# Two-slot down-projection output in PSUM, with its evacuation moved to the head of the next tile and the planner's clock adjusted

A Trainium2 kernel in raw Bass, reviewed for correctness before it was run.

## The reference

~~~python
import numpy as np
import jax
import jax.numpy as jnp
def _softmax(x, axis=-1):
    return jax.nn.softmax(x, axis=axis)
def _gelu(x):
    return jax.nn.gelu(x, approximate=True)
def _silu(x):
    return jax.nn.silu(x)
def _sigmoid(x):
    return jax.nn.sigmoid(x)
def _layernorm(x, axis=-1, eps=1e-05):
    m = jnp.mean(x, axis=axis, keepdims=True)
    v = jnp.var(x, axis=axis, keepdims=True)
    return (x - m) / jnp.sqrt(v + eps)
def _scatter_add(tgt, idx, src, axis=0):
    return tgt.at[idx].add(src)
def _segment_sum(src, seg, n):
    return jax.ops.segment_sum(src, seg, n)
kernel_name = 'mk_macaron_d1_jaxref_r8_cd50b3'
def setup_inputs(seed: int=0):
    np.random.seed(seed)
    _w = jnp.asarray
    def _L0_attn_setup():
        import jax, jax.numpy as jnp
        import numpy as np
        B, S, D = (4, 256, 128)
        def _wkv(k, v, time_decay, u):
            w = -jnp.exp(time_decay)
            b, s, d = k.shape
            aa = jnp.zeros((b, d), k.dtype)
            bb = jnp.zeros((b, d), k.dtype)
            pp = jnp.full((b, d), -1e+30, k.dtype)
            def step(carry, kv):
                aa, bb, pp = carry
                kk, vv = kv
                ww = u + kk
                p = jnp.maximum(pp, ww)
                e1 = jnp.exp(pp - p)
                e2 = jnp.exp(ww - p)
                out = (e1 * aa + e2 * vv) / (e1 * bb + e2)
                ww2 = w + pp
                p2 = jnp.maximum(ww2, kk)
                e1b = jnp.exp(ww2 - p2)
                e2b = jnp.exp(kk - p2)
                return ((e1b * aa + e2b * vv, e1b * bb + e2b, p2), out)
            _, outs = jax.lax.scan(step, (aa, bb, pp), (k.transpose(1, 0, 2), v.transpose(1, 0, 2)))
            return outs.transpose(1, 0, 2)
        key = jax.random.key(seed)
        ks = jax.random.split(key, 10)
        s = 0.02
        return {'x': jax.random.normal(ks[0], (B, S, D), jnp.float32), 'time_mix_k': jax.random.uniform(ks[1], (1, 1, D), jnp.float32), 'time_mix_v': jax.random.uniform(ks[2], (1, 1, D), jnp.float32), 'time_mix_r': jax.random.uniform(ks[3], (1, 1, D), jnp.float32), 'time_decay': jax.random.normal(ks[4], (D,), jnp.float32) * 0.1, 'time_first': jax.random.normal(ks[5], (D,), jnp.float32) * 0.1, 'Wk': jax.random.normal(ks[6], (D, D), jnp.float32) * s, 'Wv': jax.random.normal(ks[7], (D, D), jnp.float32) * s, 'Wr': jax.random.normal(ks[8], (D, D), jnp.float32) * s, 'Wo': jax.random.normal(ks[9], (D, D), jnp.float32) * s}
    _L0_attn_in = _L0_attn_setup()
    def _L0_ffn_setup():
        import jax, jax.numpy as jnp
        import numpy as np
        TOP_K = 2
        key = jax.random.key(seed)
        ks = jax.random.split(key, 5)
        B, T, D, F, E = (4, 256, 128, 512, 8)
        s = 0.02
        return {'x': jax.random.normal(ks[0], (B, T, D), jnp.float32), 'gate_w': jax.random.normal(ks[1], (D, E), jnp.float32) * s, 'w1': jax.random.normal(ks[2], (E, D, F), jnp.float32) * s, 'w3': jax.random.normal(ks[3], (E, D, F), jnp.float32) * s, 'w2': jax.random.normal(ks[4], (E, F, D), jnp.float32) * s}
    _L0_ffn_in = _L0_ffn_setup()
    _d = {'L0_attn_x': _L0_attn_in['x'], 'L0_attn_time_mix_k': _L0_attn_in['time_mix_k'], 'L0_attn_time_mix_v': _L0_attn_in['time_mix_v'], 'L0_attn_time_mix_r': _L0_attn_in['time_mix_r'], 'L0_attn_time_decay': _L0_attn_in['time_decay'], 'L0_attn_time_first': _L0_attn_in['time_first'], 'L0_attn_Wk': _L0_attn_in['Wk'], 'L0_attn_Wv': _L0_attn_in['Wv'], 'L0_attn_Wr': _L0_attn_in['Wr'], 'L0_attn_Wo': _L0_attn_in['Wo'], 'L0_ffn_gate_w': _L0_ffn_in['gate_w'], 'L0_ffn_w1': _L0_ffn_in['w1'], 'L0_ffn_w3': _L0_ffn_in['w3'], 'L0_ffn_w2': _L0_ffn_in['w2']}
    _x0 = _d['L0_attn_x']
    _d['L0_attn_x'] = jax.random.normal(jax.random.fold_in(jax.random.key(seed), 1), (8, 512, 128), dtype=_x0.dtype)
    del _x0
    return _d
def reference(L0_attn_x, L0_attn_time_mix_k, L0_attn_time_mix_v, L0_attn_time_mix_r, L0_attn_time_decay, L0_attn_time_first, L0_attn_Wk, L0_attn_Wv, L0_attn_Wr, L0_attn_Wo, L0_ffn_gate_w, L0_ffn_w1, L0_ffn_w3, L0_ffn_w2):
    def _L0_attn_ref(x, time_mix_k, time_mix_v, time_mix_r, time_decay, time_first, Wk, Wv, Wr, Wo):
        import jax, jax.numpy as jnp
        import numpy as np
        B, S, D = (4, 256, 128)
        def _wkv(k, v, time_decay, u):
            w = -jnp.exp(time_decay)
            b, s, d = k.shape
            aa = jnp.zeros((b, d), k.dtype)
            bb = jnp.zeros((b, d), k.dtype)
            pp = jnp.full((b, d), -1e+30, k.dtype)
            def step(carry, kv):
                aa, bb, pp = carry
                kk, vv = kv
                ww = u + kk
                p = jnp.maximum(pp, ww)
                e1 = jnp.exp(pp - p)
                e2 = jnp.exp(ww - p)
                out = (e1 * aa + e2 * vv) / (e1 * bb + e2)
                ww2 = w + pp
                p2 = jnp.maximum(ww2, kk)
                e1b = jnp.exp(ww2 - p2)
                e2b = jnp.exp(kk - p2)
                return ((e1b * aa + e2b * vv, e1b * bb + e2b, p2), out)
            _, outs = jax.lax.scan(step, (aa, bb, pp), (k.transpose(1, 0, 2), v.transpose(1, 0, 2)))
            return outs.transpose(1, 0, 2)
        shifted = jnp.concatenate([jnp.zeros_like(x[:, :1, :]), x[:, :-1, :]], axis=1)
        xk = x * time_mix_k + shifted * (1.0 - time_mix_k)
        xv = x * time_mix_v + shifted * (1.0 - time_mix_v)
        xr = x * time_mix_r + shifted * (1.0 - time_mix_r)
        k = jnp.einsum('bsd,ed->bse', xk, Wk)
        v = jnp.einsum('bsd,ed->bse', xv, Wv)
        r = jax.nn.sigmoid(jnp.einsum('bsd,ed->bse', xr, Wr))
        wkv = _wkv(k, v, time_decay, time_first)
        out = jnp.einsum('bsd,ed->bse', r * wkv, Wo)
        return out
    def _L0_ffn_ref(x, gate_w, w1, w3, w2):
        import jax, jax.numpy as jnp
        import numpy as np
        TOP_K = 2
        logits = jnp.einsum('btd,de->bte', x, gate_w)
        probs = jax.nn.softmax(logits, axis=-1)
        expert_weights, expert_indices = jax.lax.top_k(probs, TOP_K)
        expert_weights = expert_weights / expert_weights.sum(-1, keepdims=True)
        E = w1.shape[0]
        out = jnp.zeros_like(x)
        for i in range(E):
            wi = jnp.where(expert_indices == i, expert_weights, 0.0).sum(-1)
            h = jax.nn.silu(jnp.einsum('btd,df->btf', x, w1[i])) * jnp.einsum('btd,df->btf', x, w3[i])
            out = out + jnp.einsum('btf,fd->btd', h, w2[i]) * wi[..., None]
        return out
    x = L0_attn_x
    x = x + 0.5 * _L0_ffn_ref(_layernorm(x, axis=-1), L0_ffn_gate_w, L0_ffn_w1, L0_ffn_w3, L0_ffn_w2)
    x = x + _L0_attn_ref(_layernorm(x, axis=-1), L0_attn_time_mix_k, L0_attn_time_mix_v, L0_attn_time_mix_r, L0_attn_time_decay, L0_attn_time_first, L0_attn_Wk, L0_attn_Wv, L0_attn_Wr, L0_attn_Wo)
    x = x + 0.5 * _L0_ffn_ref(_layernorm(x, axis=-1), L0_ffn_gate_w, L0_ffn_w1, L0_ffn_w3, L0_ffn_w2)
    return x
_drawn_inputs = setup_inputs
def setup_inputs(seed=0):
    import zlib
    import numpy as np
    out = dict(_drawn_inputs(seed))
    spreads = {}
    factors = {'L0_attn_time_mix_k': 8.0,
     'L0_attn_time_mix_v': 8.0,
     'L0_attn_time_mix_r': 8.0,
     'L0_attn_time_decay': 8.0,
     'L0_attn_time_first': 8.0,
     'L0_attn_Wk': 8.0,
     'L0_attn_Wv': 4.048,
     'L0_attn_Wr': 8.0,
     'L0_attn_Wo': 4.162,
     'L0_ffn_gate_w': 7.76,
     'L0_ffn_w1': 6.832,
     'L0_ffn_w3': 6.801,
     'L0_ffn_w2': 6.792}
    for name, (base, spread) in spreads.items():
        noise = np.random.default_rng([zlib.crc32(name.encode()), seed]).standard_normal(out[name].shape)
        drawn = base * np.exp(spread * noise) if base else spread * noise
        out[name] = jnp.asarray(drawn.astype(out[name].dtype))
    for name, factor in factors.items():
        out[name] = (out[name] * factor).astype(out[name].dtype)
    return out
~~~

## The kernel before

This version passed the check below.

Parts that the change does not touch are left out, as marked.

~~~python
from collections import Counter, namedtuple
from contextlib import ExitStack
import concourse.bass as bass
from concourse import mybir
ALU = mybir.AluOpType
ACT = mybir.ActivationFunctionType
AX = mybir.AxisListType
F32 = mybir.dt.float32
F16 = mybir.dt.float16
BF16 = mybir.dt.bfloat16
I32 = mybir.dt.int32
U8 = mybir.dt.uint8
P = 128
B, S, D = 8, 512, 128
E, F, TOPK = 8, 512, 2
FC = F // P
JU = S // P
FIRST = (2, 2, 2, 2)
SECOND = (3, 3, 2)
UNITS = FIRST + SECOND
R1 = len(FIRST)
RUNS = len(UNITS)
SET = tuple(r % R1 for r in range(RUNS))
SETS = max(SET) + 1
U0 = tuple(sum(UNITS[r // R1 * R1:r]) for r in range(RUNS))
UG = max(UNITS)
JG = UG * JU
T = 128
STEPS = tuple((u * S * TOPK + E * (T - 1)) // T for u in UNITS)
SINGLES = E + 1
PAIRS = tuple((n - SINGLES) // 2 for n in STEPS)
NQ = tuple(n + SINGLES for n in PAIRS)
ROWS = tuple(max(STEPS[g::R1]) * T for g in range(SETS))
START = tuple(sum(STEPS[:r]) for r in range(RUNS + 1))
QSTART = tuple(sum(NQ[:r]) for r in range(RUNS + 1))
TILES = START[RUNS]
assert all(n == 2 * p + SINGLES for n, p in zip(STEPS, PAIRS)) and len(SECOND) <= R1
UPW, DNW = 4 * F // 2, FC * D
WORDS = UPW + DNW
EPS = 1e-5
WS = 64.0
MAGIC = 0x5F3759DF
NEG = -1e30
BIG = 3e38
STEEP = 60.0
XSLOTS = 3
SLOTS = 3
YSLOTS = 4
RING = 6
SKEW = 3
NORM = ("stats", "rsqrt", "norm", "hi", "lo", "turn", "xnT", "logits", "keep")
MIX = ("combine", "mstats", "mrsqrt", "mnorm", "hi_m", "lo_m", "turn_m", "xT", "pk", "k", "pv", "v", "peak", "pr", "r",
       "gaps", "exps", "sum_a", "sum_b", "weigh", "divide", "divide2", "att", "out", "add")
CHOOSE = ("pick", "pick2", "count", "place", "place2", "scatter", "tiles", "weights")
FINISH = ("combine", "write")
MIX_DONE = MIX.index("att") + 1
NEEDS = {"turn": ("norm",), "pv": ("xT",), "pr": ("xT",), "peak": ("k",), "gaps": ("peak",), "sum_a": ("exps", "v"),
         "sum_b": ("exps",), "divide": ("weigh", "r"), "scatter": ("place2",), "tiles": ("place2",),
         "weights": ("pick2",)}
HOLDS = [("turn", "A", "xnT"), ("turn_m", "A", "xT"), ("pv", "A", "v"), ("out", "A", "add"), ("count", "A", "place2"),
         ("logits", "B", "keep"), ("pk", "B", "k"), ("pr", "B", "r"), ("count", "B", "place"),
         ("xnT", "xnT", "keep"), ("pick", "routing", "weights"), ("peak", "gaps", "exps"), ("exps", "exps", "weigh"),
         ("sum_a", "sums", "att")]
WORK = {"dve": {"combine": 2.6, "stats": 1.3, "mstats": 1.3, "rsqrt": 2.2, "mrsqrt": 2.2, "lo": 0.7, "lo_m": 0.7,
                "peak": 2.0, "gaps": 1.4, "sum_a": 1.9, "sum_b": 1.9, "weigh": 1.4, "divide": 1.6, "divide2": 1.8,
                "att": 1.6, "add": 0.7, "pick": 1.7, "pick2": 1.8, "place": 2.3, "place2": 2.0, "tiles": 0.9,
                "weights": 0.2},
        "act": {"norm": 1.7, "mnorm": 1.7, "hi": 0.6, "hi_m": 0.6, "xnT": 0.6, "keep": 0.2, "xT": 1.0, "k": 0.6,
                "v": 0.6, "r": 0.6, "exps": 4.3},
        "pe": {"turn": 0.45, "logits": 0.9, "turn_m": 0.85, "pk": 1.3, "pv": 1.3, "pr": 1.3, "count": 0.9, "out": 0.9},
        "sp": {"write": 0.0, "scatter": 0.0}}
ENGINE = {step: eng for eng in WORK for step in WORK[eng]}
UP, TURN, DOWN, COPY_T, COPY_Y, SILU, H = 0.67, 0.055, 0.92, 0.3, 0.28, 0.6, 0.69
HOP, LAND, SEND, LOAD = 0.1, 2.6, 1.1, 2.3
SLIP = {"dve": 7.0, "act": 4.1, "pe": 1.4}
SPACE = 1.5
EARLY = -1
LEAD = 2
def tile_of(t):
    run = max(r for r in range(RUNS) if START[r] <= t)
    i = t - START[run]
    if i < 2 * PAIRS[run]:
        return QSTART[run] + i // 2, i % 2, 2
    return QSTART[run] + i - PAIRS[run], 0, 1
TILE_OF = [tile_of(t) for t in range(TILES)]
FIRST_STEP = [next(t for t in range(TILES) if TILE_OF[t][0] == q) for q in range(QSTART[RUNS])]
def last_step(q):
    return FIRST_STEP[q] + TILE_OF[FIRST_STEP[q]][2] - 1
class Chain:
    def __init__(self, steps, run, unit, due, start, follows=()):
        self.steps, self.run, self.unit, self.due, self.start = steps, run, unit, due, start
        self.follows, self.ends = list(follows), {}
    def next(self):
        return self.steps[len(self.ends)] if len(self.ends) < len(self.steps) else None
    def end(self):
        return self.ends.get(self.steps[-1])
class Clock:
    def __init__(self):
        self.free = dict.fromkeys(("pe", "act", "dve", "sp", "pool"), 0.0)
        self.h, self.y, self.rT, self.turned = {}, {}, {}, {}
        self.rows = {0: 0.0}
        self.turn(0, 0.0)
    def turn(self, q, at):
        run, n = max(r for r in range(RUNS) if QSTART[r] <= q), TILE_OF[FIRST_STEP[q]][2]
        at = max(at, self.rows[run], self.rT.get(q - 1, 0.0))
        at += 2 * n * TURN
        self.free["act"] = self.rT[q] = max(self.free["act"], at + HOP) + n * COPY_T
        return at
    def tile(self, t):
        q, half, _ = TILE_OF[t]
        up1 = max(self.free["pe"], self.rT[q] + HOP, self.h.get(t - 2, 0.0) + HOP) + UP
        turned = self.turn(q + 1, up1) if t + 1 < TILES and TILE_OF[t + 1][1] == 0 else up1
        up3 = turned + UP
        silu = max(self.free["act"], up1 + HOP) + SILU
        self.h[t] = self.free["dve"] = max(self.free["dve"], silu + HOP, up3 + HOP) + H
        self.free["act"], self.free["pe"] = silu, up3
        if t >= SKEW:
            down = max(up3, self.y.get(t - SKEW - 1, 0.0) + HOP) + DOWN
            self.y[t - SKEW] = max(silu, down + HOP) + COPY_Y
            self.free["act"], self.free["pe"] = self.y[t - SKEW], down
def make_plan():
    chains, mixed, gathered = [], {}, {}
    def chain(*args):
        chains.append(Chain(*args))
        return chains[-1]
    def route(run, normed):
        chain(CHOOSE, run, 0, (START[run], 0), 0.0, normed)
    never = 1e9
    route(1, [])
    for run in range(2, R1):
        route(run, [chain(NORM, run, b, (START[run], 1), 0.0) for b in range(UNITS[run])])
    for g in range(R1):
        for b in range(UNITS[g]):
            u = U0[g] + b
            need = next(r for r in range(R1, RUNS) if U0[r] <= u < U0[r] + UNITS[r])
            mixed[u] = gathered[g, b] = chain(MIX, g, b, (START[need], 2 + u), never)
        for run in range(R1, RUNS):
            if U0[run] + UNITS[run] in range(U0[g] + 1, U0[g] + UNITS[g] + 1):
                route(run, [chain(NORM, run, b, (START[run], 1), 0.0, [mixed[U0[run] + b]])
                            for b in range(UNITS[run])])
    for run in range(R1, RUNS - 1):
# ... lines 142 to 157 left out
    clock, transfers, waiting = Clock(), [], []
    free, held, freed = clock.free, {}, {}
    normed = []
    left = {run: UNITS[run] * JU * TOPK for run in range(1, RUNS)}
    def ready(c):
        step, ends = c.next(), c.ends
        lane = [other for other in chains[:chains.index(c)] if other.steps is c.steps]
        if step is None or c.start == never or any(len(other.ends) <= len(ends) for other in lane):
            return None
        times = [c.start] + [ends[need] for need in NEEDS.get(step, c.steps[max(len(ends) - 1, 0):len(ends)])
                             if need in ends]
        if not ends:
            times += [other.end() for other in c.follows]
        if step == "xT":
            times += [other.ends.get("att") for other in lane[:-1]]
        if step == "keep":
            times += [other.ends.get("pick2") for other in chains if other.steps is CHOOSE and other.run < c.run]
        if step in ("norm", "mnorm") and len(normed) >= XSLOTS:
            old = normed[-XSLOTS]
            times.append(old.ends.get("lo_m" if old.steps is MIX else "turn"))
        takes = [what for first, what, _ in HOLDS if first == step]
        frees = [what for _, what, last in HOLDS if last == step]
        times += [freed.get(what, 0.0) if what in frees or held.get(what) is None else None for what in takes]
        if any(t is None for t in times):
            return None
        return max(times) + HOP
    def put(c, tile, at):
        step = c.next()
        eng = ENGINE[step]
        free[eng] = c.ends[step] = max(free[eng], at) + WORK[eng][step]
        plan.append((tile, step, c.run, c.unit))
        if step in ("norm", "mnorm"):
# ... lines 190 to 200 left out
    def send(tile, until):
        while True:
            now = [w for w in waiting if w[1] <= until and not (w[2] == "gather" and any(
                c.next() == "combine" for c in chains if c.unit == w[4][0][0] and gathered.get((c.run, c.unit)) is c
                and c.run < w[3]))]
            at = max([free["pool"]] + [min((w[1] for w in now), default=until)])
            if not now or at >= until:
                return
            due, asked, name, run, many = first = min(now)
            free["pool"] = max(free["pool"], asked) + SPACE
            transfers.append((tile, name, run, *many.pop(0)))
            if name == "scatter":
                left[run] -= 1
                if not left[run]:
                    clock.rows[run] = free["pool"] + LAND + LOAD
            if not many:
                waiting.remove(first)
                if name == "gather":
                    gathered[run, transfers[-1][3]].start = free["pool"] + LAND
    def choose(limits):
        best = None
# ... lines 222 to 236 left out
    for tile in range(TILES):
        clock.tile(tile)
# ... lines 239 to 259 left out
PLAN, TRANSFERS, _ = make_plan()
# ... lines 261 to 263 left out
def run_of(t):
    return max(r for r in range(RUNS) if START[r] <= t)
def wait(eng, sem, value):
    if not isinstance(value, int) or value > 0:
        eng.wait_ge(sem, value)
def in_order(tile, step, before_tiles=None):
    for _, name, run, b in (p for p in PLAN if p[0] == EARLY):
        step(name, run, b)
    if before_tiles:
        before_tiles()
    for t in range(TILES):
        tile(t)
        for _, name, run, b in (p for p in PLAN if p[0] == t):
            step(name, run, b)
def last_steps(step):
    for _, name, run, b in (p for p in PLAN if p[0] == TILES):
        step(name, run, b)
def macaron_kernel(nc, x, channel_vecs, att_w, gate, w1, w3, w2, out):
    with ExitStack() as ctx:
        def sb(name, shape, dt=F32):
            return ctx.enter_context(nc.sbuf_tensor(name, shape, dt))
        def ps(name, shape, dt=F32):
            return ctx.enter_context(nc.psum_tensor(name, shape, dt))
        def sem(name):
            return ctx.enter_context(nc.semaphore(name))
        rows_in = [nc.dram_tensor(f"rows_in{g}", (ROWS[g], 2 * D), F16, kind="Internal").ap() for g in range(SETS)]
        rows_out = [nc.dram_tensor(f"rows_out{g}", (ROWS[g], D), F32, kind="Internal").ap() for g in range(SETS)]
# ... lines 291 to 306 left out
        e_desc = sb("e_desc", [P, JG, E])
        t_iota = sb("t_iota", [P, max(PAIRS + (SINGLES,)), E])
        stats = sb("stats", [P, JU, 6])
        mv = sb("mv", [P, B, JU, 2])
# ... lines 311 to 330 left out
        ne = sb("ne", [P, 5, E])
        tcmp = sb("tcmp", [P, max(NQ), E])
        teid = sb("teid", [P, max(NQ)])
        slotf = sb("slotf", [P, TOPK, JG])
        slot = sb("slot", [P, 2, B * JU], I32)
# ... lines 336 to 338 left out
        rin = sb("rin", [P, SLOTS, 2, 2 * D], F16)
        rT = sb("rT", [P, 2, 2, 2 * T], F16)
        sil = sb("sil", [P, 2, FC * T])
        h = sb("h", [P, RING, FC * T])
        yrow = sb("yrow", [P, YSLOTS, D])
        yg = sb("yg", [P, UG, TOPK, JU, D])
        xT = sb("xT", [P, 2, 2, S + 2], F16)
        kk = sb("kk", [P, 2, S])
        vv = sb("vv", [P, 2, S])
        tr = sb("tr", [P, 2, S])
        stage_w = shared[:].rearrange("p (a k f) -> p a k f", a=2, k=E)
        used = [0]
        def part(cols):
            used[0] += cols
            return shared[:, used[0] - cols:used[0]]
        pp, aa, bb = (part(S + 1) for _ in range(3))
        dd, mn, e1, kv, num, den, tm, att = (part(S) for _ in range(8))
        mxx, e2 = (part(2 * S).rearrange("p (a s) -> p a s", a=2) for _ in range(2))
        pa = [ps(f"pa{q}", [P, FC * T]) for q in range(2)]
        pb = [ps(f"pb{q}", [P, FC * T]) for q in range(2)]
        pT = ps("pT", [P, 2, 2 * T], F16)
        py = ps("py", [P, D])
        bkA = ps("bkA", [P, S])
        bkB = ps("bkB", [P, S])
        s_x = [sem(f"x_in{g}") for g in range(R1)]
        s_gate = sem("gate_in")
        s_vecs = sem("vecs_in")
        s_attw = sem("att_w_in")
        s_stage = [sem(f"stage_in{i}") for i in range(E)]
        s_w2 = sem("w2_in")
        s_zrow = sem("zrow_made")
        s_fill = [sem(f"rows_zeroed{g}") for g in range(SETS)]
        s_rest = [sem(f"more_rows_zeroed{g}") for g in range(SETS)]
        s_const = sem("const_made")
        s_uphi = sem("up_hi_made")
        s_uplo = sem("up_lo_made")
        s_qf = sem("qkv_folded")
        s_qhi = sem("qkv_hi_made")
        s_qlo = sem("qkv_lo_made")
        s_wexp = sem("decay_exp_made")
        s_chain = sem("dve_chain")
        s_rstd = sem("rstd_made")
        s_xn = sem("xn_made")
# ... lines 382 to 399 left out
        s_y = sem("down_done")
        s_yrow = sem("y_copied")
        s_yst = [sem(f"y_stored{i}") for i in range(YSLOTS)]
        s_gat = [sem(f"gathered{b}") for b in range(UG)]
        s_comb = sem("combined")
# ... lines 405 to 411 left out
        A_STEPS = ("turn", "turn_m", "pv", "out", "count")
        B_STEPS = ("logits", "pk", "pr", "count")
        NORMS = ("norm", "mnorm")
        RSQRTS = ("rsqrt", "mrsqrt")
        SPLITS = {"norm": "hi", "mnorm": "hi_m"}
# ... lines 417 to 429 left out
        def _(sp):
# ... lines 431 to 448 left out
            def load(q):
                t = FIRST_STEP[q]
                run, n = run_of(t), TILE_OF[t][2]
                if t == START[run]:
                    sp.wait_ge(s_scat[SET[run]], 16 * TOPK * JU * sum(UNITS[SET[run]:run + 1:R1]))
                wait(sp, s_turn, q - SLOTS + 1)
                at = (t - START[run]) * T
                sp.dma_start(rin[:, q % SLOTS, 0:n, :],
                             rows_in[SET[run]][at:at + n * T, :].rearrange("(n p) c -> p n c", p=P)
                             ).then_inc(s_rin[q % SLOTS], 16)
            def store(t):
                run = run_of(t)
                at = (t - START[run]) * T
                sp.wait_ge(s_yrow, t + 1)
                sp.dma_start(rows_out[SET[run]][at:at + T, :], yrow[:, t % YSLOTS, :]
                             ).then_inc(s_yst[t % YSLOTS], 16)
            def step(name, run, b):
                if name == "write":
# ... lines 467 to 469 left out
            for q in range(SLOTS):
                load(q)
            for t in range(TILES + SKEW + 1):
                if t < TILES and TILE_OF[t][1] == 0 and TILE_OF[t][0] + SLOTS < QSTART[RUNS]:
                    load(TILE_OF[t][0] + SLOTS)
                if t > SKEW:
                    store(t - SKEW - 1)
                for _, name, run, b in (p for p in PLAN if p[0] == t < TILES):
                    step(name, run, b)
            last_steps(step)
            sp.wait_ge(s_out, 16 * B)
        @block.gpsimd
        def _(pool):
# ... lines 483 to 491 left out
            pool.iota(e_desc[:], [[0, JG], [-1, E]], E, 0, allow_small_or_imprecise_dtypes=True).then_inc(s_const, 1)
            pool.iota(t_iota[:], [[1, max(PAIRS + (SINGLES,))], [0, E]], 0, 0, allow_small_or_imprecise_dtypes=True).then_inc(s_const, 1)
            def scatter(run, b, j, c):
                g = SET[run]
                at = (U0[run] + b) * JU + j
                if (b, j, c) == (0, 0, 0):
                    pool.wait_ge(s_slots, run + 1)
                    pool.wait_ge(s_lo, max(count(("lo", "lo_m"), ("lo", run, i)) for i in range(UNITS[run])))
                    pool.wait_ge(s_fill[g], 16)
                    if run >= R1 and ROWS[g] > STEPS[g] * T:
# ... lines 502 to 505 left out
            def gather(run, b, j, c):
                at = (U0[run] + b) * JU + j
                if (b, j, c) == (0, 0, 0):
                    for k in range(YSLOTS):
                        pool.wait_ge(s_yst[k], 16 * len(range(k, START[run + 1], YSLOTS)))
                if (j, c) == (0, 0):
                    before = [p[1:] for p in PLAN if p[1] == "gather" and p[3] == b]
# ... lines 513 to 522 left out
            for gate, name, *one in TRANSFERS:
                wait(pool, s_h, gate)
                if name == "scatter":
                    scatter(*one)
                else:
                    gather(*one)
            for one in every(RUNS - 1, range(UNITS[-1])):
                gather(*one)
        @block.scalar
        def _(act):
            act.wait_ge(s_vecs, 16)
            act.activation(wdec[:, 0:1], vecs[:, 3:4], ACT.Exp).then_inc(s_wexp, 1)
            def split(e):
                act.wait_ge(s_stage[e], 32)
                act.activation(up_w[:, e, 0::2, :], stage_w[:, :, e, :], ACT.Copy, scale=WS).then_inc(s_uphi, 1)
            def split_mix():
                act.wait_ge(s_qf, 1)
                act.activation(qkv_w[:, :, 0, :], qkv_f[:], ACT.Copy, scale=WS).then_inc(s_qhi, 1)
            def copy_T(q):
                n = TILE_OF[FIRST_STEP[q]][2] * T
                act.wait_ge(s_turn, q + 1)
                if q >= 2:
                    act.wait_ge(s_up3, last_step(q - 2) + 1)
                act.activation(rT[:, q % 2, :, 0:n], pT[:, :, 0:n], ACT.Copy).then_inc(s_rT, 1)
            def copy_y(t):
                act.wait_ge(s_y, t + 1)
                wait(act, s_yst[t % YSLOTS], 16 * (t // YSLOTS))
                act.activation(yrow[:, t % YSLOTS, :], py[:], ACT.Copy).then_inc(s_yrow, 1)
            def tile(t):
                if t + 1 < TILES and TILE_OF[t + 1][1] == 0:
                    copy_T(TILE_OF[t + 1][0])
                act.wait_ge(s_up1, t + 1)
                act.activation(sil[:, t % 2, :], pa[t % 2][:], ACT.Silu, scale=1.0 / WS).then_inc(s_sil, 1)
                if t >= SKEW:
                    copy_y(t - SKEW)
            def normalise(name, run, b):
                u, js = units(run, b)
                i, at = count(NORMS, (name, run, b)), xn_slot(name, run, b)
                scale = "mrsqrt" if name == "mnorm" else "rsqrt"
                act.wait_ge(s_rstd, count(RSQRTS, (scale, run, 0 if (scale, run < 2) == ("rsqrt", True) else b)))
                if i > XSLOTS:
                    order = [p[1:] for p in PLAN if p[1] in NORMS]
                    old, orun, ob = order[i - XSLOTS - 1]
                    act.wait_ge(s_lo, count(("lo", "lo_m"), ("lo" if old == "norm" else "lo_m", orun, ob)))
                    if old == "norm":
                        act.wait_ge(s_afull, count(A_STEPS, ("turn", orun, ob)))
                for j in range(JU):
                    ins = act.activation(xn[:, at, j, :], xres[:, js, :][:, j, :], ACT.Identity,
                                         bias=shift[:, u, j:j + 1], scale=rstd[:, u, j:j + 1])
                ins.then_inc(s_xn, 1)
            def step(name, run, b):
                u, js = units(run, b)
                me = (name, run, b)
                if name == "split":
                    split(b)
                if name in NORMS:
                    normalise(name, run, b)
                if name in ("hi", "hi_m"):
                    src = ("norm" if name == "hi" else "mnorm", run, b)
                    act.wait_ge(s_xn, count(NORMS, src))
                    act.activation(parts[:, js, 0:D], xn[:, xn_slot(*src), :, :], ACT.Copy).then_inc(s_hi, 1)
                if name == "xnT":
                    act.wait_ge(s_afull, count(A_STEPS, ("turn", run, b)))
                    wait(act, s_bfull, count(("xnT",), me) and last_logits(run, b))
                    act.activation(xnT[:], bkA[:], ACT.Copy).then_inc(s_aread, 1)
                if name == "keep":
                    act.wait_ge(s_bfull, count(B_STEPS, ("logits", run, b)))
                    wait(act, s_chosen, run)
                    act.activation(logit[:, b * JU:(b + 1) * JU, :],
                                   bkB[:, 0:JU * E].rearrange("p (j e) -> p j e", e=E), ACT.Copy).then_inc(s_bread, 1)
                if name == "count":
                    act.wait_ge(s_chosen, run + 1)
                    jg = JU * UNITS[run]
                    act.activation(ed[:, 0, 0:jg], ed[:, 1, 0:jg], ACT.Tanh, scale=0.5).then_inc(s_ed, 1)
                if name == "xT":
                    act.wait_ge(s_afull, count(A_STEPS, ("turn_m", run, b)))
                    act.activation(xT[:, u % 2, :, 2:S + 2], bkA[:].bitcast(F16).rearrange("p (h s) -> p h s", h=2),
                                   ACT.Copy).then_inc(s_aread, 1)
                if name == "k":
                    act.wait_ge(s_bfull, count(B_STEPS, ("pk", run, b)))
                    wait(act, s_att, count(("att",), ("att", run, b)) - 2)
                    act.activation(kk[:, u % 2, :], bkB[:], ACT.Copy, scale=1.0 / WS).then_inc(s_bread, 1)
                if name == "v":
                    act.wait_ge(s_afull, count(A_STEPS, ("pv", run, b)))
                    act.activation(vv[:, u % 2, :], bkA[:], ACT.Copy, scale=0.5 / WS).then_inc(s_aread, 1)
                if name == "r":
                    act.wait_ge(s_bfull, count(B_STEPS, ("pr", run, b)))
                    act.activation(tr[:, u % 2, :], bkB[:], ACT.Tanh, scale=0.5 / WS).then_inc(s_bread, 1)
                if name == "exps":
                    act.wait_ge(s_min, count(("gaps",), ("gaps", run, b)))
                    wait(act, s_sums, count(("weigh",), ("weigh", run, b)) - 1)
                    act.activation(e1, mn, ACT.Exp)
                    act.activation(e2[:], mxx[:], ACT.Exp, scale=-1.0).then_inc(s_exp, 1)
            def last_logits(run, b):
                i = count(("logits",), ("logits", run, b))
                order = [p[1:] for p in PLAN if p[1] == "logits"]
                return count(B_STEPS, order[i - 2]) if i >= 2 else 0
            def before_tiles():
                act.wait_ge(s_zrow, 1)
                for g in range(2, R1):
                    load_x(act, g)
                for g in range(1, R1):
                    fill(act, g, 0, STEPS[g] * T, s_fill)
                for g in range(SETS):
                    if ROWS[g] > STEPS[g] * T:
                        fill(act, g, STEPS[g] * T, ROWS[g], s_rest)
                copy_T(0)
                split_mix()
            in_order(tile, step, before_tiles=before_tiles)
            for t in range(TILES - SKEW, TILES):
                copy_y(t)
        @block.vector
        def _(dve):
            chained = [0]
            def link(ins):
                chained[0] += 1
                ins.then_inc(s_chain, 1)
                dve.wait_ge(s_chain, chained[0])
            dve.memset(zrow[:], 0.0).then_inc(s_zrow, 1)
            dve.memset(ones16[:], 1.0)
            dve.memset(one_s[:], 1.0)
            dve.memset(pc[:, 0:1], 0.0)
            dve.memset(sc[:, 0:1], 0.0)
            dve.memset(wfull[:], 0.0)
            dve.memset(eid[:], 0)
            link(dve.memset(xT[:, :, :, 0:2], 0.0))
            def statistics(run, b):
                u, js = units(run, b)
                for j in range(JU):
                    ins = dve.bn_stats(stats[:, j, :], xres[:, js, :][:, j, :])
                link(ins)
# ... lines 654 to 678 left out
            def pick_expert(run, c):
# ... lines 680 to 683 left out
                if c == 0:
                    dve.wait_ge(s_const, 7)
                    dve.wait_ge(s_bread, max(count(B_STEPS, ("logits", run, b)) for b in range(UNITS[run])))
                src = masked if c else lg
                link(dve.tensor_reduce(mx[c][:, 0:jg], src, AX.X, ALU.max))
                link(dve.tensor_tensor(first, src, per_token(mx[c]), ALU.is_equal))
                link(dve.tensor_tensor(first, first, e_desc[:, 0:jg, :], ALU.mult))
                link(dve.tensor_reduce(kx[:, 0:jg], first, AX.X, ALU.max))
                link(dve.tensor_tensor(picked, e_desc[:, 0:jg, :], per_token(kx), ALU.is_equal))
                if c == 0:
                    link(dve.scalar_tensor_tensor(masked, picked, -BIG, lg, ALU.mult, ALU.add))
                else:
                    wait(dve, s_ed, run)
                    dve.tensor_tensor(ed[:, 1, 0:jg], mx[1][:, 0:jg], mx[0][:, 0:jg], ALU.subtract)
                    dve.tensor_tensor(chosen[:, 0:jg, :], picks[:, 0, 0:jg, :], picks[:, 1, 0:jg, :],
# ... lines 699 to 774 left out
            def tile(t):
                dve.wait_ge(s_sil, t + 1)
                dve.wait_ge(s_up3, t + 1)
                if t >= RING:
                    dve.wait_ge(s_y, last_step(TILE_OF[t - RING][0]) + 1)
                dve.tensor_tensor(h[:, t % RING, :], sil[:, t % 2, :], pb[t % 2][:], ALU.mult).then_inc(s_h, 1)
            def combine(run, b):
                u, js = units(run, b)
# ... lines 783 to 793 left out
            def step(name, run, b):
# ... lines 795 to 820 left out
                if name == "peak":
                    dve.wait_ge(s_bread, count(B_STEPS, ("pk", run, b)))
                    link(dve.tensor_tensor_scan(pp[:, 1:], wfull[:], k, NEG, ALU.add, ALU.max))
                    link(dve.scalar_tensor_tensor(dd, pp[:, 0:S], vecs[:, 4:5], k, ALU.subtract, ALU.subtract))
                if name == "gaps":
                    wait(dve, s_exp, count(("exps",), ("exps", run, b)) - 1)
                    dve.tensor_scalar(mn, dd, wdec[:, 1:2], 0.0, ALU.add, ALU.min)
                    dve.tensor_scalar(mxx[:, 0, :], dd, -STEEP, None, ALU.max)
                    dve.tensor_scalar(mxx[:, 1, :], dd, wdec[:, 1:2], 0.0, ALU.add, ALU.max).then_inc(s_min, 1)
                if name == "sum_a":
                    dve.wait_ge(s_exp, count(("exps",), ("exps", run, b)))
# ... lines 832 to 864 left out
        def _(pe):
            pe.wait_ge(s_const, 7)
            weight_bytes = ffn_w[:].rearrange("p e w -> p (e w)").bitcast(U8)
            def turn_tile(q):
                pe.wait_ge(s_rin[q % SLOTS], 16 * (q // SLOTS + 1))
                wait(pe, s_rT, q)
                for n in range(TILE_OF[FIRST_STEP[q]][2]):
                    for part in range(2):
                        mm = pe.transpose(pT[:, part, n * T:(n + 1) * T],
                                          rin[:, q % SLOTS, n, part * D:(part + 1) * D], ident16[:])
                mm.then_inc(s_turn, 1)
            def up(t, bank, w):
                q, half, n = TILE_OF[t]
                cols = n * T
                for i in range(FC // n):
                    c = half * (FC // n) + i
                    for k, (wp, xp) in enumerate(((0, 0), (0, 1), (1, 0))):
                        at = 2 * ((w + wp) * F + c * P)
                        mm = pe.matmul(bank[:, i * cols:(i + 1) * cols],
                                       weight_bytes[:, bass.ds(experts[q] * 4 + at, 2 * P)].bitcast(F16),
                                       rT[:, q % 2, xp, 0:cols], start=(k == 0), stop=(k == 2))
                return mm
            def down(t):
                q, block, n = TILE_OF[t]
                cols, per = n * T, FC // n
                wait(pe, s_yrow, t)
                for c in range(FC):
                    w = weight_bytes[:, bass.ds(experts[q] * 4 + 4 * (UPW + c * D), 4 * D)].bitcast(F32)
                    at = c % per * cols + block * T
                    mm = pe.matmul(py[:], h[:, (FIRST_STEP[q] + c // per) % RING, at:at + T], w, start=(c == 0),
                                   stop=(c == FC - 1))
                mm.then_inc(s_y, 1)
            experts = {}
            def load_experts(run):
                pe.wait_ge(s_eid, run + 1)
                _, found = nc.values_load_multi_w_load_instructions(
                    eid[0:1, QSTART[run]:QSTART[run + 1]], engines=(mybir.EngineType.PE,), min_val=0,
                    max_val=(E - 1) * WORDS,
                    skip_runtime_bounds_check_because="tiles() writes a count of experts, at most E - 1, times WORDS")
                for k in range(NQ[run]):
                    experts[QSTART[run] + k] = found[k]
            def tile(t):
                q, half, _ = TILE_OF[t]
                if t in START:
                    load_experts(run_of(t))
                if half == 0:
                    pe.wait_ge(s_rT, q + 1)
                wait(pe, s_h, t - 1)
                up(t, pa[t % 2], 0).then_inc(s_up1, 1)
                if t + 1 < TILES and TILE_OF[t + 1][1] == 0:
                    turn_tile(TILE_OF[t + 1][0])
                up(t, pb[t % 2], 2).then_inc(s_up3, 1)
                if t >= SKEW:
                    down(t - SKEW)
            def bank_free(s_read, uses):
                wait(pe, s_read, uses - 1)
            def project(u, i, bank):
                n = 0
                for f, start in ((i, 2), (3 + i, 1)):
                    for wp, xp in ((0, 0), (0, 1), (1, 0)):
                        mm = pe.matmul(bank[:], qkv_w[:, f, wp, :], xT[:, u % 2, xp, start:start + S],
                                       start=(n == 0), stop=(n == 5))
                        n += 1
                return mm
            def step(name, run, b):
                u, js = units(run, b)
# ... lines 931 to 935 left out
                if name == "turn":
                    pe.wait_ge(s_xn, count(NORMS, ("norm", run, b)))
                    for j in range(JU):
                        mm = pe.transpose(bkA[:, j * P:(j + 1) * P], xn[:, xn_slot("norm", run, b), j, :], ident[:])
                    mm.then_inc(s_afull, 1)
                if name == "logits":
                    pe.wait_ge(s_gate, 16)
                    pe.wait_ge(s_aread, count(A_STEPS, ("turn", run, b)))
                    for j in range(JU):
                        mm = pe.matmul(bkB[:, j * E:(j + 1) * E], xnT[:, j * P:(j + 1) * P], gate_w[:],
                                       start=True, stop=True)
                    mm.then_inc(s_bfull, 1)
                if name == "count":
                    pe.wait_ge(s_chosen, run + 1)
                    jg = UNITS[run] * JU
                    flat = chosen[:].rearrange("p j e -> p (j e)")
                    for j in range(jg):
                        mm = pe.matmul(bkB[:, 0:E], ones16[:], flat[:, j * E:(j + 1) * E], start=(j == 0),
                                       stop=(j == jg - 1))
                    mm.then_inc(s_bfull, 1)
                    pe.matmul(bkA[:, 0:jg * E], upper[:], flat[:, 0:jg * E], start=True, stop=False)
                    for j in range(1, jg):
                        mm = pe.matmul(bkA[:, j * E:jg * E], ones16[:], flat[:, 0:(jg - j) * E], start=False,
                                       stop=(j == jg - 1))
                    mm.then_inc(s_afull, 1)
                if name == "turn_m":
                    pe.wait_ge(s_lo, count(("lo", "lo_m"), ("lo_m", run, b)))
                    a16 = bkA[:].bitcast(F16)
                    for part in range(2):
                        for j in range(JU):
                            mm = pe.transpose(a16[:, part * S + j * P:part * S + (j + 1) * P],
                                              parts[:, u * JU + j, part * D:(part + 1) * D], ident16[:])
                    mm.then_inc(s_afull, 1)
                if name == "pk":
                    pe.wait_ge(s_qlo, 1)
# ... lines 971 to 976 left out
                if name == "out":
                    pe.wait_ge(s_att, count(("att",), ("att", run, b)))
                    for j in range(JU):
                        mm = pe.matmul(bkA[:, j * P:(j + 1) * P], att[:, j * P:(j + 1) * P], att_raw[:, 3, :],
                                       start=True, stop=True)
                    mm.then_inc(s_afull, 1)
            def weights_in():
                turn_tile(0)
                pe.wait_ge(s_uplo, E)
                pe.wait_ge(s_w2, 16 * E)
            in_order(tile, step, before_tiles=weights_in)
            pe.wait_ge(s_h, TILES)
            for t in range(TILES - SKEW, TILES):
                down(t)
def kernel(L0_attn_x, L0_attn_time_mix_k, L0_attn_time_mix_v, L0_attn_time_mix_r, L0_attn_time_decay,
           L0_attn_time_first, L0_attn_Wk, L0_attn_Wv, L0_attn_Wr, L0_attn_Wo, L0_ffn_gate_w, L0_ffn_w1,
# ... lines 993 to 1008 left out
    args = [nc.dram_tensor(f"in_{n}", a.shape, mybir.dt.from_np(a.dtype), kind="ExternalInput").ap()
            for n, a in arrays.items()]
    out = nc.dram_tensor("out_0", (B, S, D), F32, kind="ExternalOutput").ap()
# ... lines 1012 to 1015 left out
~~~

## The change

The change gives the down-projection two output slots, `py[:, t % 2, :]`, so that TensorE can start `down(t)` while ScalarE is still to copy out tile t-1. The evacuation `copy_y` moves to the front of the following tile. PE's wait is relaxed by one count to match, and the planner's `Clock` and `SLIP` are updated to model the new order.

~~~diff
--- before.py
+++ after.py
@@ -71,9 +71,9 @@
         "sp": {"write": 0.0, "scatter": 0.0}}
 ENGINE = {step: eng for eng in WORK for step in WORK[eng]}
 UP, TURN, DOWN, COPY_T, COPY_Y, SILU, H = 0.67, 0.055, 0.92, 0.3, 0.28, 0.6, 0.69
 HOP, LAND, SEND, LOAD = 0.1, 2.6, 1.1, 2.3
-SLIP = {"dve": 7.0, "act": 4.1, "pe": 1.4}
+SLIP = {"dve": 7.0, "act": 4.1, "pe": 2.0}
 SPACE = 1.5
 EARLY = -1
 LEAD = 2
 def tile_of(t):
@@ -108,17 +108,17 @@
         return at
     def tile(self, t):
         q, half, _ = TILE_OF[t]
         up1 = max(self.free["pe"], self.rT[q] + HOP, self.h.get(t - 2, 0.0) + HOP) + UP
+        if t > SKEW:
+            self.free["act"] = self.y[t - SKEW - 1] = max(self.free["act"], self.down + HOP) + COPY_Y
         turned = self.turn(q + 1, up1) if t + 1 < TILES and TILE_OF[t + 1][1] == 0 else up1
         up3 = turned + UP
         silu = max(self.free["act"], up1 + HOP) + SILU
         self.h[t] = self.free["dve"] = max(self.free["dve"], silu + HOP, up3 + HOP) + H
         self.free["act"], self.free["pe"] = silu, up3
         if t >= SKEW:
-            down = max(up3, self.y.get(t - SKEW - 1, 0.0) + HOP) + DOWN
-            self.y[t - SKEW] = max(silu, down + HOP) + COPY_Y
-            self.free["act"], self.free["pe"] = self.y[t - SKEW], down
+            self.free["pe"] = self.down = max(up3, self.y.get(t - SKEW - 2, 0.0) + HOP) + DOWN
 def make_plan():
     chains, mixed, gathered = [], {}, {}
     def chain(*args):
         chains.append(Chain(*args))
@@ -356,9 +356,9 @@
         mxx, e2 = (part(2 * S).rearrange("p (a s) -> p a s", a=2) for _ in range(2))
         pa = [ps(f"pa{q}", [P, FC * T]) for q in range(2)]
         pb = [ps(f"pb{q}", [P, FC * T]) for q in range(2)]
         pT = ps("pT", [P, 2, 2 * T], F16)
-        py = ps("py", [P, D])
+        py = ps("py", [P, 2, D])
         bkA = ps("bkA", [P, S])
         bkB = ps("bkB", [P, S])
         s_x = [sem(f"x_in{g}") for g in range(R1)]
         s_gate = sem("gate_in")
@@ -546,16 +546,16 @@
                 act.activation(rT[:, q % 2, :, 0:n], pT[:, :, 0:n], ACT.Copy).then_inc(s_rT, 1)
             def copy_y(t):
                 act.wait_ge(s_y, t + 1)
                 wait(act, s_yst[t % YSLOTS], 16 * (t // YSLOTS))
-                act.activation(yrow[:, t % YSLOTS, :], py[:], ACT.Copy).then_inc(s_yrow, 1)
+                act.activation(yrow[:, t % YSLOTS, :], py[:, t % 2, :], ACT.Copy).then_inc(s_yrow, 1)
             def tile(t):
+                if t > SKEW:
+                    copy_y(t - SKEW - 1)
                 if t + 1 < TILES and TILE_OF[t + 1][1] == 0:
                     copy_T(TILE_OF[t + 1][0])
                 act.wait_ge(s_up1, t + 1)
                 act.activation(sil[:, t % 2, :], pa[t % 2][:], ACT.Silu, scale=1.0 / WS).then_inc(s_sil, 1)
-                if t >= SKEW:
-                    copy_y(t - SKEW)
             def normalise(name, run, b):
                 u, js = units(run, b)
                 i, at = count(NORMS, (name, run, b)), xn_slot(name, run, b)
                 scale = "mrsqrt" if name == "mnorm" else "rsqrt"
@@ -628,9 +628,9 @@
                         fill(act, g, STEPS[g] * T, ROWS[g], s_rest)
                 copy_T(0)
                 split_mix()
             in_order(tile, step, before_tiles=before_tiles)
-            for t in range(TILES - SKEW, TILES):
+            for t in range(TILES - SKEW - 1, TILES):
                 copy_y(t)
         @block.vector
         def _(dve):
             chained = [0]
@@ -886,13 +886,13 @@
                 return mm
             def down(t):
                 q, block, n = TILE_OF[t]
                 cols, per = n * T, FC // n
-                wait(pe, s_yrow, t)
+                wait(pe, s_yrow, t - 1)
                 for c in range(FC):
                     w = weight_bytes[:, bass.ds(experts[q] * 4 + 4 * (UPW + c * D), 4 * D)].bitcast(F32)
                     at = c % per * cols + block * T
-                    mm = pe.matmul(py[:], h[:, (FIRST_STEP[q] + c // per) % RING, at:at + T], w, start=(c == 0),
+                    mm = pe.matmul(py[:, t % 2, :], h[:, (FIRST_STEP[q] + c // per) % RING, at:at + T], w, start=(c == 0),
                                    stop=(c == FC - 1))
                 mm.then_inc(s_y, 1)
             experts = {}
             def load_experts(run):
~~~

## The check

The check is the build for the chip, then a run in the instruction-level simulator with its race detector on. The run must end, and the outputs must be finite and agree with the reference within bounds. The ways it can end:

A. it passes
B. a data race: two accesses to the same memory (SBUF, PSUM or DRAM) that nothing orders, a PSUM bank conflict among them
C. a semaphore race: a wait that different increments can meet, or an increment or clear that is not ordered with a wait and can change what the wait sees
D. deadlock or hang: instructions wait on each other for ever, whether the build finds the cycle, the simulator stops, or the run times out
E. NaN or inf turns up in an output or on the way
F. wrong values: finite, but they differ from the reference by more than the check allows
G. a read of memory that was never written or still holds another tile's data, or an access out of bounds
H. the build refuses the kernel: no space, an operand or instruction that the hardware rules do not allow, or a check of the builder such as low-precision accumulation
I. the chip stops the program with an error

## The review, before the run

**py, the PSUM output of down().** This is the riskiest place. PE writes `py[:, t % 2, :]` in `down(t)`, and ScalarE reads it in `copy_y(t)`.

- Read after write: `act.wait_ge(s_y, t + 1)` holds `copy_y(t)` behind `down(t)`. This is sound.
- Reuse of the same half: `wait(pe, s_yrow, t - 1)` means copies 0..t-2 are done, so `copy_y(t-2)` has left the half that `down(t)` overwrites. By address this is sound.
- By bank it is not. `py = ps("py", [P, 2, D])` is 2 x 128 fp32, or 1 KiB per partition, so both halves lie in one 2 KiB bank on all four quadrants. `pa` (2), `pb` (2), `pT`, `bkA` and `bkB` hold the other seven banks, so no eighth bank is left for a second slot.

The Trainium skill's "PSUM — Partial Sum Buffer" says two engines touching one bank and quadrant at once collide, even at disjoint columns. It says the guard must be by bank, not by address.

Take t = 10. ScalarE's `tile(10)` opens with `copy_y(6)`, which reads half 0. PE's `tile(10)` ends with `down(7)`, which writes half 1. The nearest waits of PE's own tile code before `down(7)` are:

- `s_yrow >= 6`: copies 0..5 only.
- `s_h >= 9`: h(8), hence Silu(8).
- `s_rT` for tile 10's group: a `copy_T` issued by ScalarE's tile 9 or earlier.
- `turn_tile`'s waits: a load, and an earlier `copy_T`.

None of these reaches ScalarE's `tile(10)`. In the other direction, `copy_y(6)` waits for `s_y >= 7`, which is `down(6)`, not `down(7)`. Nothing orders the pair. The old `wait(pe, s_yrow, t)` did order it, and the patch removes exactly that edge.

With 177 tiles (4 x 23 + 31 + 31 + 23) the pair recurs at almost every tile. Overlap in time is also plausible. ScalarE's planned steps, such as `exps` at 4.3 µs, sit between `tile(t-1)` and `copy_y(t-4)`. PE meanwhile can finish both `up` calls and enter a `down` of about 0.92 µs.

**Accumulation bits.** `start=(c == 0)` clears bits over the whole bank but leaves the data. The other half's group is already closed and is only read, and `logits` and `out` already put several groups in one bank. Values should be right.

**Counts of copies.** The loop runs `copy_y` for 0..TILES-5, and the tail `range(TILES - SKEW - 1, TILES)` adds the last four. That gives 177 increments of `s_yrow`, matching the stores. The last `down` waits for 175.

**Deadlock.** `copy_y(t-4)` in tile t needs `down(t-4)` from PE's tile t-1. `down(t-3)` needs `copy_y(t-5)` from ScalarE's tile t-1. SP's `store(t-4)` needs the copy from ScalarE's tile t, which needs only `store(t-8)`. DVE's `h(t)` needs at most `down(t-5)`, from PE's tile t-2. All these edges point backwards. In the tail, `down(TILES-2)` needs `copy_y(TILES-4)`, whose own down already ran.

**yrow and s_yst.** There are four slots, and `16 * (t // YSLOTS)` still waits for `store(t-4)`. Increments of one semaphore stay ordered.

**h, sil, pa, pb, rT, pT.** Their waits do not go through `s_yrow` and are unchanged.

**Planner.** `self.down` is set at t = SKEW and first read at t = SKEW + 1. `clock.y[t - SKEW]` now appears one tile later. A use of it in the omitted lines could raise at build, which is a small risk. A changed `PLAN` shifts steps, but the run-time waits are computed from the plan.

**Shapes and space.** The matmul output is 128 fp32 columns within one bank, and the copy shapes agree.

The least trusted place is `wait(pe, s_yrow, t - 1)` together with the one-bank `py`.

A 16%, B 76%, C 1%, D 3%, E 0.5%, F 1%, G 0.5%, H 1.5%, I 0.5%

Forecast: B

## The result

The version failed with a data race.

~~~text
PsumBankConflict: PSUM bank conflict (core 0): PE WRITE(py) and the earlier Activation READ(py) both use PSUM bank 5, partitions 0-31, and nothing orders them: the earlier instruction is Activation instruction #55 and engine PE is only synchronized with Activation instructions through #52. Two engines may not access one 2048-byte PSUM bank within the same 32-partition quadrant at the same time, reads included and whether or not their bytes overlap (here partitions 0-127 on Activation and 0-127 on PE): the bank is one single-ported RAM per partition and the hardware does not arbitrate. On trn2 the NEFF runs to completion and NRT reports TRAINIUM_NC_ERROR_TYPE_PSUM_COLLISION (NRT_EXEC_COMPLETED_WITH_ERR, code 1004), a colliding read can return corrupted data and a colliding Activation or DVE write is mostly dropped; measured for every pairing of a PE write, an Activation read or write and a DVE read or write in one block, clean across quadrants and across banks. Order the two with a semaphore wait, or put them on different banks. (neuron-cc's scheduler fences such pairs, in a pass concourse does not run; Tile serializes the accesses to each PSUM bank.)
Prior Instruction I-1870 : ACT Activation wait:S[down_done]>=1 out=[dt.float32@yrow_set:[[512, 128], [1, 128]]] in=[dt.float32@py_set:[[256, 128], [1, 128]], 0, 1, 0] func=ActivationFunctionType.Copy  update:S[y_copied]++1
Current Instruction I-6246 :  PE Matmult out=[dt.float32@py_set+128:[[256, 128], [1, 128]]] in=[dt.float32@ffn_w_set:R[PE_tmp_6183][[12288, 128], [1, 128]], dt.float32@h_set+128:[[3072, 128], [1, 128]]] start_tensor_calc=True stop_tensor_calc=False tile_size=(128, 128) tile_position=(0, 0) 
~~~

## The repair

A later version passed the same check. Against the failing version:

~~~diff
--- before.py
+++ after.py
@@ -66,19 +66,19 @@
                 "att": 1.6, "add": 0.7, "pick": 1.7, "pick2": 1.8, "place": 2.3, "place2": 2.0, "tiles": 0.9,
                 "weights": 0.2},
         "act": {"norm": 1.7, "mnorm": 1.7, "hi": 0.6, "hi_m": 0.6, "xnT": 0.6, "keep": 0.2, "xT": 1.0, "k": 0.6,
                 "v": 0.6, "r": 0.6, "exps": 4.3},
         "pe": {"turn": 0.45, "logits": 0.9, "turn_m": 0.85, "pk": 1.3, "pv": 1.3, "pr": 1.3, "count": 0.9, "out": 0.9},
         "sp": {"write": 0.0, "scatter": 0.0}}
 ENGINE = {step: eng for eng in WORK for step in WORK[eng]}
 UP, TURN, DOWN, COPY_T, COPY_Y, SILU, H = 0.67, 0.055, 0.92, 0.3, 0.28, 0.6, 0.69
 HOP, LAND, SEND, LOAD = 0.1, 2.6, 1.1, 2.3
-SLIP = {"dve": 7.0, "act": 4.1, "pe": 2.0}
+SLIP = {"dve": 6.5, "act": 3.1, "pe": 2.0}
 SPACE = 1.5
 EARLY = -1
 LEAD = 2
 def tile_of(t):
     run = max(r for r in range(RUNS) if START[r] <= t)
     i = t - START[run]
     if i < 2 * PAIRS[run]:
         return QSTART[run] + i // 2, i % 2, 2
     return QSTART[run] + i - PAIRS[run], 0, 1
@@ -111,19 +111,19 @@
         up1 = max(self.free["pe"], self.rT[q] + HOP, self.h.get(t - 2, 0.0) + HOP) + UP
         if t > SKEW:
             self.free["act"] = self.y[t - SKEW - 1] = max(self.free["act"], self.down + HOP) + COPY_Y
         turned = self.turn(q + 1, up1) if t + 1 < TILES and TILE_OF[t + 1][1] == 0 else up1
         up3 = turned + UP
         silu = max(self.free["act"], up1 + HOP) + SILU
         self.h[t] = self.free["dve"] = max(self.free["dve"], silu + HOP, up3 + HOP) + H
         self.free["act"], self.free["pe"] = silu, up3
         if t >= SKEW:
-            self.free["pe"] = self.down = max(up3, self.y.get(t - SKEW - 2, 0.0) + HOP) + DOWN
+            self.free["pe"] = self.down = max(up3, self.y.get(t - SKEW - 1, 0.0) + HOP) + DOWN
 def make_plan():
     chains, mixed, gathered = [], {}, {}
     def chain(*args):
         chains.append(Chain(*args))
         return chains[-1]
     def route(run, normed):
         chain(CHOOSE, run, 0, (START[run], 0), 0.0, normed)
     never = 1e9
     route(1, [])
@@ -351,19 +351,19 @@
         def part(cols):
             used[0] += cols
             return shared[:, used[0] - cols:used[0]]
         pp, aa, bb = (part(S + 1) for _ in range(3))
         dd, mn, e1, kv, num, den, tm, att = (part(S) for _ in range(8))
         mxx, e2 = (part(2 * S).rearrange("p (a s) -> p a s", a=2) for _ in range(2))
         pa = [ps(f"pa{q}", [P, FC * T]) for q in range(2)]
         pb = [ps(f"pb{q}", [P, FC * T]) for q in range(2)]
         pT = ps("pT", [P, 2, 2 * T], F16)
-        py = ps("py", [P, 2, D])
+        py = ps("py", [P, D])
         bkA = ps("bkA", [P, S])
         bkB = ps("bkB", [P, S])
         s_x = [sem(f"x_in{g}") for g in range(R1)]
         s_gate = sem("gate_in")
         s_vecs = sem("vecs_in")
         s_attw = sem("att_w_in")
         s_stage = [sem(f"stage_in{i}") for i in range(E)]
         s_w2 = sem("w2_in")
         s_zrow = sem("zrow_made")
@@ -541,19 +541,19 @@
             def copy_T(q):
                 n = TILE_OF[FIRST_STEP[q]][2] * T
                 act.wait_ge(s_turn, q + 1)
                 if q >= 2:
                     act.wait_ge(s_up3, last_step(q - 2) + 1)
                 act.activation(rT[:, q % 2, :, 0:n], pT[:, :, 0:n], ACT.Copy).then_inc(s_rT, 1)
             def copy_y(t):
                 act.wait_ge(s_y, t + 1)
                 wait(act, s_yst[t % YSLOTS], 16 * (t // YSLOTS))
-                act.activation(yrow[:, t % YSLOTS, :], py[:, t % 2, :], ACT.Copy).then_inc(s_yrow, 1)
+                act.activation(yrow[:, t % YSLOTS, :], py[:], ACT.Copy).then_inc(s_yrow, 1)
             def tile(t):
                 if t > SKEW:
                     copy_y(t - SKEW - 1)
                 if t + 1 < TILES and TILE_OF[t + 1][1] == 0:
                     copy_T(TILE_OF[t + 1][0])
                 act.wait_ge(s_up1, t + 1)
                 act.activation(sil[:, t % 2, :], pa[t % 2][:], ACT.Silu, scale=1.0 / WS).then_inc(s_sil, 1)
             def normalise(name, run, b):
                 u, js = units(run, b)
@@ -881,23 +881,23 @@
                     for k, (wp, xp) in enumerate(((0, 0), (0, 1), (1, 0))):
                         at = 2 * ((w + wp) * F + c * P)
                         mm = pe.matmul(bank[:, i * cols:(i + 1) * cols],
                                        weight_bytes[:, bass.ds(experts[q] * 4 + at, 2 * P)].bitcast(F16),
                                        rT[:, q % 2, xp, 0:cols], start=(k == 0), stop=(k == 2))
                 return mm
             def down(t):
                 q, block, n = TILE_OF[t]
                 cols, per = n * T, FC // n
-                wait(pe, s_yrow, t - 1)
+                wait(pe, s_yrow, t)
                 for c in range(FC):
                     w = weight_bytes[:, bass.ds(experts[q] * 4 + 4 * (UPW + c * D), 4 * D)].bitcast(F32)
                     at = c % per * cols + block * T
-                    mm = pe.matmul(py[:, t % 2, :], h[:, (FIRST_STEP[q] + c // per) % RING, at:at + T], w, start=(c == 0),
+                    mm = pe.matmul(py[:], h[:, (FIRST_STEP[q] + c // per) % RING, at:at + T], w, start=(c == 0),
                                    stop=(c == FC - 1))
                 mm.then_inc(s_y, 1)
             experts = {}
             def load_experts(run):
                 pe.wait_ge(s_eid, run + 1)
                 _, found = nc.values_load_multi_w_load_instructions(
                     eid[0:1, QSTART[run]:QSTART[run + 1]], engines=(mybir.EngineType.PE,), min_val=0,
                     max_val=(E - 1) * WORDS,
                     skip_runtime_bounds_check_because="tiles() writes a count of experts, at most E - 1, times WORDS")
~~~

## Which parts matter

Each of these was run through the same check:

- only the part of the repair at lines 75 to 75 (from `SLIP = {"dve": 7.0, "act": 4.1, "pe": 2.0}`) of the failing version: failed with a data race, as before
- only the part of the repair at lines 120 to 120 (from `self.free["pe"] = self.down = max(up3, self.y.get(t - SKEW - 2, 0.0) +`) of the failing version: failed with a data race, as before
- only the part of the repair at lines 360 to 360 (from `py = ps("py", [P, 2, D])`) of the failing version: was refused by the build ("IndexError: too many indices for AP: access pattern is 2-dimensional, but 3 were indexed /   line 631, in _: in_order(tile, step, before_tiles=before_tiles) /   line 275, in in_order: tile(t)")
- only the part of the repair at lines 550 to 550 (from `act.activation(yrow[:, t % YSLOTS, :], py[:, t % 2, :], ACT.Copy).then`) of the failing version: was refused by the build ("AssertionError: activation free size mismatch: AP[0] has 128 elements per partition, AP[1] has 256 elements per partition /   line 631, in _: in_order(tile, step, before_tiles=before_tiles) /   line 275, in in_order: tile(t)")
- only the part of the repair at lines 890 to 890 (from `wait(pe, s_yrow, t - 1)`) of the failing version: passed the check
- only the part of the repair at lines 894 to 894 (from `mm = pe.matmul(py[:, t % 2, :], h[:, (FIRST_STEP[q] + c // per) % RING`) of the failing version: was refused by the build ("AssertionError: matmul output free dimension mismatch: expected 128 (rhs free dimension), but got 256 /   line 987, in _: in_order(tile, step, before_tiles=weights_in) /   line 275, in in_order: tile(t)")

## Why

**The fault.** Two lines cause it together. `py = ps("py", [P, 2, D])` gives each partition 2 x 128 fp32, or 1 KiB, so both halves lie in one 2 KiB bank, which the tool calls bank 5. `wait(pe, s_yrow, t - 1)` then frees `down(t)` once copies 0..t-2 are done. That is enough for the half being overwritten, because `copy_y(t-2)` was its last reader. It leaves `copy_y(t-1)`, which reads the other half of the same bank, with no order against `down(t)`.

**The reported pair.** The ScalarE read carries `wait:S[down_done]>=1` and reads `py_set` at offset 0, so it is `copy_y(0)`. The PE write goes to `py_set+128`, the half for odd t, and has `start_tensor_calc=True`, so it is the first matmul of a `down`. `down(3)` and later ones wait for at least two copies, which covers `copy_y(0)`. That leaves `down(1)`, and `h_set+128` agrees: ring slot 0, block 1, which is tile 1 of pair 0.

For `down(1)` the wait value is 0. The helper issues a wait only when `value > 0`, so nothing on `s_yrow` is emitted.

Both instructions belong to tile 4 of their engines. ScalarE opens it with `copy_y(t - SKEW - 1)`, that is `copy_y(0)`. PE closes it with `down(t - SKEW)`, that is `down(1)`. PE's other waits there are `s_rT >= 3`, met by `copy_T(2)` from ScalarE's tile 3, and `s_h >= 3`, which implies Silu(2). Both precede `copy_y(0)` in ScalarE's order. That fits the tool's statement that PE is synchronized only through #52 while the read is #55. The exact numbering depends on planned steps not printed.

Going the other way, `copy_y(0)` waits only for `down(0)`, so it is not ordered before or after `down(1)`.

**The repair.** The run of line 890 alone decides it. Restoring `wait(pe, s_yrow, t)` passed the check with the two-slot `py` still in place. For `down(1)` it waits for one copy, `copy_y(0)`. In general it waits for `copy_y(t-1)`, the last copy that can be in flight. This is a cure: the semaphore increment comes from the copy itself, so the bank is idle on ScalarE when PE writes it.

The other lines do not cure the race:

- The `SLIP` line and the `Clock` line each failed with the same kind of race when run alone. They affect only the plan.
- Lines 360, 550 and 894 return `py` to one slot. Each alone was refused by the build for an index or size mismatch, because they only make sense together. All three without line 890 is not run. The missing wait would still be missing, and the two accesses would then share bytes as well.

With the full wait back, the second half buys no overlap, so dropping it is a simplification. Moving `copy_y` to the head of the next tile survives in the repair and is not at fault.

**Not settled.** The tool stopped at the first pair. That later tiles repeat it follows from the waits, not from a run. No timing is shown, so the runs do not say what either version gains or loses in speed.

## On a chip

Yes, if the two accesses overlap in time. The Trainium skill's "PSUM — Partial Sum Buffer" and the tool message say the hardware does not arbitrate: the run ends with status 1004, and a colliding ScalarE read can return wrong data, which here would go into `yrow` and on to `rows_out`. No chip run is shown, so how often `down(t)` really meets `copy_y(t-1)` is not known.

## The review in hindsight

The review forecast B and named the cause. The deciding step was to test the relaxed wait by bank after it had passed by address: "both halves lie in one 2 KiB bank on all four quadrants". It then listed the waits of PE's own tile code before the `down` and showed that none reaches the copy. It also named `wait(pe, s_yrow, t - 1)` together with the one-bank `py` as the least trusted place. The run of line 890 alone confirms the first, and the tool's bank report the second.

Its worked example was t = 10, with `copy_y(6)` against `down(7)`. The tool reported the first instance, tile 4, with `copy_y(0)` against `down(1)`. There the helper drops the wait altogether because its value is 0. The review did not count out that first trip, but this did not change the argument.

"Values should be right" was argued from the accumulation bits alone. It does not cover a collision on a chip, where the review's own source says colliding reads return wrong data.

## What to carry to other kernels

When a PSUM tile is split into two slots for double buffering, work out the bytes per partition: two slots inside one 2 KiB bank, on the same 32-partition quadrants, are still one resource for two engines. A wait relaxed from t to t - 1 must then be checked against the copy of the other slot, not only against the last reader of the slot being overwritten. For slots that cover all 128 partitions, real overlap needs a second bank, so count the banks already taken before the wait is loosened. Count the first trips by hand too, since a helper that skips waits of value 0 leaves no edge at all there.
